# A change to a kernel

A Trainium2 kernel in raw Bass. Each change is traced through the code before it is run; then its result is given, and at the end why.

## The inputs

From the reference program:

~~~python
kernel_name = 'mk_decoder_preln_d1_seqx_r4_9ad3fe'
~~~

The reference program's inputs, by name, type and shape:

~~~text
x: float32 [16, 128, 256]
ctx_1024: float32 [16, 128, 256]
L0_attn_latent_w: float32 [256, 72]
L0_attn_latent_b: float32 [72]
L0_attn_Wd_w: float32 [16, 256, 72]
L0_attn_Wd_b: float32 [16, 72]
L0_attn_out_w: float32 [1152, 256]
L0_attn_out_b: float32 [256]
L0_xattn_w: float32 [1, 1, 256]
L0_xattn_u: float32 [1, 1, 256]
L0_ffn_router_w: float32 [8, 256]
L0_ffn_w_gate: float32 [8, 512, 256]
L0_ffn_w_up: float32 [8, 512, 256]
L0_ffn_w_down: float32 [8, 256, 512]
~~~

## The kernel

This version passes the check below. Parts that the changes do not touch are left out, as marked.

~~~python
import numpy as np
import concourse.bass as bass
from concourse import mybir
from contextlib import ExitStack
B, T, C = 16, 128, 256
H, L = 16, 72
NE, F = 8, 512
GB = 4
NG = B // GB
NU = NG * 16
EPS = 1e-5
TN = B * T
# ... lines 13 to 15 left out
PHASES = [-(-(2 * n - NE * (TW - 1)) // TW) for n in (TN * 3 // 4, TN * 7 // 8)] + [NT]
NX = 4
SHARE, SHARE_TILES = 0.9, 4.0
# ... lines 19 to 28 stand in the diff
    order = []
    def emit(*step):
        order.append(step)
# ... lines 32 to 42 left out
    def own(it, *locks):
        while any(st[k] for k in locks):
            yield -1
        for k in locks:
            st[k] = True
        r = yield from it
        for k in locks:
            st[k] = False
        return r
# ... lines 52 to 60 left out
    def ln1_stats(g):
        yield from stats(1, g, 0, GB)
        ln1.add(g)
# ... lines 64 to 99 left out
    def stage_a(g):
        yield from own(a_norm(g), "norm")
        yield from a_kv(g)
# ... lines 103 to 190 left out
    def plan(i):
        emit("p1", i)
        yield 2.0
        emit("p2", i)
        planned.add(i)
        yield 2.0
    def stage_e(g, b0, nb):
        while g + b0 // 2 > 0 and g + b0 // 2 - 1 not in xd:
            yield -1
        yield from own(e_ln2(g, b0, nb), "norm")
        yield
        yield from e_sig(g, b0, nb)
        yield from rest(5)
        emit("out", g, b0, nb)
# ... lines 205 to 219 stand in the diff
            now[0] += 1
            credit[0] = min(credit[0] + st["share"], st["share"] + 0.1)
            for i, parts_ in enumerate(beside):
                while credit[0] > 0 and parts_ and parts_[0][0] <= n and wake[i] <= now[0]:
                    c = next(parts_[0][1], "end")
                    if c == "end":
                        parts_.pop(0)
                    elif c is not None and c < 0:
                        wake[i] = now[0] - c
                    else:
                        credit[0] -= c or 0.6
    def finish(n, until):
        st["rush"] = True
        while not until():
            assert any(p and p[0][0] <= n for p in beside)
            for i, parts_ in enumerate(beside):
                if parts_ and parts_[0][0] <= n and next(parts_[0][1], "end") == "end":
                    parts_.pop(0)
# ... lines 238 to 251 stand in the diff
            if phase(j) in planned:
# ... lines 253 to 274 stand in the diff
        if 2 <= n < NU + 2:
            emit("Y", n - 2)
        turn(n, 2)
        if n == NU:
# ... lines 279 to 288 left out
    st.update(quick=True, pace=PACE_TILES, share=SHARE_TILES, gap=GAP_TILES)
    fetched = [3]
# ... lines 291 to 297 stand in the diff
            emit("ltk", fetched[0])
# ... lines 299 to 307 left out
    split_w(0, 1)
# ... lines 309 to 315 stand in the diff
        beside_turn(j + 3)
# ... lines 317 to 335 left out
    def wait_ge(self, sem, value):
        if value > self.met.get(id(sem), 0):
            self.met[id(sem)] = value
            self.eng.wait_ge(sem, value)
def build(nc, x, ctxin, lw, lb, wd, wdb, ow, ob, xw, xu, rw, wf, out, xs, xd):
# ... lines 341 to 346 left out
    ORDER = schedule()
# ... lines 348 to 353 left out
    def nth(*s):
        return place[s]
    def before(name, at):
        return sum(s[0] == name for s in ORDER[:at])
    ctx = ExitStack()
    with ctx:
        def sb(name, shape, dt=fp32, stack=ctx):
            return stack.enter_context(nc.sbuf_tensor(name, shape, dt))
        def sem(name):
            return ctx.enter_context(nc.semaphore(name))
        X = sb("X", [128, B, C])
# ... lines 365 to 367 left out
        arena = sb("arena", [128, 3072])
# ... lines 369 to 375 left out
        SL = sb("SL", [128, NG, 2, GB], i32)
# ... lines 377 to 402 stand in the diff
        xnTs = [xnTa, xnTb]
        WF = [sb(f"WF{i}", [128, 2, 3072], f32r) for i in range(2)]
        WR = [arena, sb("WR1", [128, 3072])]
# ... lines 406 to 410 left out
        Y = [sb(f"Y{i}", [128, 2, C]) for i in range(2)]
        P = [ctx.enter_context(nc.psum_tensor(f"P{i}", [128, 512], fp32)) for i in range(6)]
        PO = ctx.enter_context(nc.psum_tensor("PO", [128, 2, 512], fp32))
        QB, SB, PTB, YB, TR = P[0], [P[1], P[2]], P[3], P[4], P[5]
        GP, UP, TG = [P[0], P[1]], [P[2], P[3]], P[4]
        off = [0]
        def piece(n):
            off[0] += n
            return small[:, off[0] - n:off[0]]
# ... lines 420 to 426 left out
        rs2 = piece(4)
        nr = piece(4)
        mr = piece(4)
        NM = [piece(4) for _ in range(2)]
# ... lines 431 to 437 stand in the diff
        rwf = piece(16)
        rt = piece(14 * 32).rearrange("p (n b e) -> p n b e", n=14, e=NE)
        io = piece(32).rearrange("p (b e) -> p b e", e=NE)
        ios = piece(32).rearrange("p (b e) -> p b e", e=NE)
        obf = piece(256)
        RUN = piece(NE)
        ecap = piece(NE)
        jio = piece(NT)
        big = piece(NT * NE).rearrange("p (j e) -> p j e", e=NE)
        big2 = piece(NT * NE).rearrange("p (j e) -> p j e", e=NE)
# ... lines 448 to 455 stand in the diff
        pad = EX[:, 3, 0:144].rearrange("p (a c) -> p a c", c=2)
# ... lines 457 to 470 left out
        s_x = [sem(f"x_loaded{g}") for g in range(NG)]
        s_small, s_wd, s_ow, s_ctx = sem("small_loaded"), sem("wd_loaded"), sem("ow_loaded"), sem("ctx_loaded")
        s_fill = sem("padding_filled")
        s_cpool, s_cact, s_cdve = sem("pool_constants"), sem("act_constants"), sem("dve_constants")
        s_zero, s_d0, s_padset, s_rowset = sem("arena_zeroed"), sem("d0_filled"), sem("padding_set"), sem("zero_row_set")
        s_vown, s_gown = sem("dve_own"), sem("pool_own")
# ... lines 477 to 488 stand in the diff
        s_nr, s_sig, s_ex, s_x2p, s_x2d = sem("half_rstd"), sem("gate"), sem("gated"), sem("x2_by_pool"), sem("x2_by_dve")
        s_lg, s_lgc, s_r2, s_rexp, s_rank, s_run, s_slot, s_wgt = (sem(n) for n in (
            "logits", "logits_copied", "choices", "gate_exps", "ranks", "run_counts", "slots", "weights"))
        s_pe_, s_pr = sem("plan_experts"), sem("plan_rows")
        s_xd = [sem(f"xd_stored{i}") for i in range(5)]
        s_sc = [sem(f"slots_scattered{i}") for i in range(5)]
        s_out = [sem(f"x2_stored{i}") for i in range(5)]
        s_tk = [sem(f"tokens_loaded{i}") for i in range(4)]
        s_wf = [[sem(f"w_loaded{i}_{k}") for k in range(3)] for i in range(2)]
        s_xg = [sem(f"rows_gathered{i}") for i in range(NX)]
        s_whi, s_wlo = [sem(f"w_hi{k}") for k in range(3)], [sem(f"w_lo{k}") for k in range(3)]
        s_tg, s_gthi, s_gtlo = sem("rows_transposed"), sem("gt_hi"), sem("gt_lo")
        s_up, s_silu, s_h, s_hrhi, s_hrlo = sem("gate_up"), sem("silu"), sem("hidden"), sem("hr_hi"), sem("hr_lo")
        s_dn, s_y, s_acc = sem("down"), sem("y_ready"), sem("y_added")
        POOLC = {n: i + 1 for i, n in enumerate(("ident", "mask", "iota", "ut", "ones"))}
        IDX = len(POOLC) + NG + 2
        ACTC = {n: i + 1 for i, n in enumerate(("lw", "identr", "mask", "ut", "onem", "onr", "ob", "ew", "eu", "wd"))}
        DVEC = {n: i + 1 for i, n in enumerate(("lw", "ob", "wdb", "ios", "ecap", "jio", "run", "wd"))}
# ... lines 507 to 514 stand in the diff
            name, a = s[0], s[1:]
            if name in ("tx", "kt", "w1", "wb", "r3") or (name == "va" and a[1] == 0) or (name == "lg" and a[3] == 0):
                tr_free[s] = last
            if name == "tx":
                last = (s_txlo if a[0] == 1 else s_xt3, xt_count(*s))
# ... lines 520 to 526 stand in the diff
                last = (s_wk, nth(*s))
            elif name == "lgc":
# ... lines 529 to 537 stand in the diff
                x2_at[a[0], a[2]] = (s_x2d if a[3] else s_x2p, x2_count[who])
            elif name == "nmb":
                xn_free[a[0], a[1], a[2]] = last_xn
# ... lines 541 to 563 stand in the diff
            for k in range(2):
                e.dma_start(xs.rearrange("(a p r) c -> a p (r c)", a=2, p=128)[k], EX[:, 3, 0:144]).then_inc(s_fill, 16)
# ... lines 566 to 577 stand in the diff
                lo, hi = GB * g + b0, GB * g + b0 + nb
                e.dma_start(ov[:, lo:hi, :], X[:, lo:hi, :]).then_inc(s_out[g + b0 // 2], 16)
            def store_xn(g, b0, nb):
                sp.wait_ge(s_xn, 2 * nth("xn", 3, g, b0, nb - 2))
                r0 = T * (GB * g + b0)
                e.dma_start(xd[r0:r0 + T * nb, :].rearrange("(b t) c -> t b c", t=T), XN[:, b0:b0 + nb, :]).then_inc(s_xd[g + b0 // 2], 16)
            def load_w(j, k):
# ... lines 585 to 591 stand in the diff
                    sp.wait_ge(s_wsum, 5 * total["wa"])
                if j > 1:
                    sp.wait_ge(s_whi[k], j - 1)
                    sp.wait_ge(s_wlo[k], j - 1)
                v = e.value_load(PI[0:1, j:j + 1], min_val=0, max_val=NE - 1)
                e.dma_start(WR[i][:, a:b], wf[bass.ds(v, 1), :, a:b].rearrange("a p n -> (a p) n")).then_inc(s_wf[i][k], 16)
            def load_tk(j):
                sp.wait_ge(s_pr, phase(j) + 1)
                for i in range(3 + phase(j)):
                    sp.wait_ge(s_sc[i], SCATTERS[i])
                sp.wait_ge(s_fill, 48)
                if j > 3:
                    sp.wait_ge(s_tk[j % 4], 16 * (j // 4))
                v = e.value_load(PI[0:1, NT + j:NT + j + 1], min_val=0, max_val=NE * CAP - TW)
                e.dma_start(TK[:, j, :, :], xs[bass.ds(v, TW), :].rearrange("(p a) c -> p a c", a=2)).then_inc(s_tk[j % 4], 16)
# ... lines 607 to 612 stand in the diff
                    store_xn(*a)
# ... lines 614 to 617 left out
            sp.wait_ge(s_acc, 32 * NT)
            for i in range(5):
                sp.wait_ge(s_sc[i], SCATTERS[i])
                sp.wait_ge(s_out[i], 16)
                sp.wait_ge(s_xd[i], 16)
        def tensor_program(e):
            pe = Waits(e)
            def mm3(o, lt, rt_, start, stop, skip=False):
                for n, (a, b) in enumerate(((0, 0), (0, 1), (1, 0))):
                    r = e.matmul(o, lt(a), rt_(b), start=start and n == 0, stop=stop and n == 2, skip_group_check=skip)
                return r
# ... lines 629 to 638 left out
            def keys(g):
                xnT = xnTs[g % 2]
                pe.wait_ge(s_txlo, xt_count("tx", 1, g, 0, GB, 1))
                pe.wait_ge(s_cact, ACTC["lw"])
                pe.wait_ge(s_cdve, DVEC["lw"])
                tr_wait("kt", g)
                for k in range(2):
                    p = mm3(TR[0:L, :], lambda a: Lw[:, a, k, :], lambda a: xnT[:, a, k, :], k == 0, k == 1)
                p.then_inc(s_kt, 1)
            def values(g, h):
                xnT = xnTs[g % 2]
                if h == 0:
                    tr_wait("va", g, h)
                for b in (2 * h, 2 * h + 1):
                    for k in range(2):
# ... lines 654 to 713 stand in the diff
                tr_wait("w1", g, k)
                for b in range(GB):
                    p = e.transpose(TR[:, 128 * b:128 * b + 128], CX[:, b, 128 * k:128 * k + 128], ident[:, :])
# ... lines 717 to 731 left out
            def ranks(g, b0, nb):
# ... lines 733 to 736 left out
                for b in range(1, nb + 1):
                    for b_ in range(b):
                        z = b == nb and b_ == b - 1
                        p = e.matmul(TR[:, NE * b:NE * b + NE], onem[:, :], Mr[:, b_, :], start=False, stop=z, skip_group_check=True)
                p.then_inc(s_rank, 1)
            def transpose_rows(j):
                pe.wait_ge(s_xg[j % NX], 32 * (j // NX + 1))
# ... lines 744 to 750 stand in the diff
                p.then_inc(s_tg, 1)
            def gate_up(j, n):
# ... lines 753 to 755 left out
                u = 2 * j + n
# ... lines 757 to 763 stand in the diff
                    pe.wait_ge(s_wlo[k0], j + 1)
# ... lines 765 to 769 left out
            def down(j):
                dn = WF[j % 2][:, :, 2048:3072].rearrange("p a (f d) -> p a f d", f=4)
                O = PO[:, j % 2, :]
# ... lines 773 to 775 left out
                if j < 2:
                    pe.wait_ge(s_add, total["add"])
# ... lines 778 to 812 left out
        def scalar_program(e):
# ... lines 814 to 830 left out
            def normalise(kind, g, b0, q):
# ... lines 832 to 839 left out
                else:
                    ac.wait_ge(s_cact, ACTC["onr"])
                for b in (q, q + 1):
                    e.activation(XN[:, b0 + b, :], X[:, GB * g + b0 + b, :], ACT.Identity, bias=nm[:, b:b + 1], scale=mvy[:, b:b + 1]).then_inc(s_xn, 1)
            def xt_hi(kind, g, b0, nb, k):
                c = slice(128 * b0, 128 * (b0 + nb))
                ac.wait_ge(s_tx, nth("tx", kind, g, b0, nb, k))
                if kind == 1:
                    if g >= 2:
                        ac.wait_ge(s_q, q_upto(g - 2))
# ... lines 850 to 897 stand in the diff
                ac.wait_ge(s_d0, 1)
# ... lines 899 to 902 left out
            def ctx_cur(g, k):
                ac.wait_ge(s_wexp, nth("w2", g, k))
                ac.wait_ge(s_cact, ACTC["eu"])
                e.activation(cuv, epv, ACT.Copy, scale=xus[:, k:k + 1]).then_inc(s_wcu, 1)
            def ctx_cur_v(g, k):
                ac.wait_ge(s_evv, nth("w4", g, k))
                e.activation(cwv, evv, ACT.Copy, scale=xus[:, k:k + 1]).then_inc(s_wcw, 1)
            def wkv_out(g, k):
                ac.wait_ge(s_wb, nth("wb", g, k))
                ac.wait_ge(s_fill, 48)
                if g >= 2:
                    ac.wait_ge(s_ex, nth(*[s for s in ORDER if s[0] == "x2" and s[1] == g - 2][-1]))
                e.activation(WK[g % 2][:, :, 128 * k:128 * k + 128], trv, ACT.Copy, scale=0.5).then_inc(s_wk, 1)
            def gate(g, b0, b):
# ... lines 917 to 922 left out
                for b_ in (b, b + 1):
                    e.activation(EX[:, b_, :], X[:, GB * g + b_, :], ACT.Tanh, bias=mr[:, b_ - b0:b_ - b0 + 1], scale=nr[:, b_ - b0:b_ - b0 + 1]).then_inc(s_sig, 1)
# ... lines 925 to 929 left out
            def w_hi(j, k):
# ... lines 931 to 937 stand in the diff
                    ac.wait_ge(s_up, 4 * (j - 1))
                e.activation(WF[i][:, 0, a:b], WR[i][:, a:b], ACT.Copy).then_inc(s_whi[k], 1)
            def rows_hi(j):
                ac.wait_ge(s_tg, j + 1)
                ac.wait_ge(s_up, 4 * (j - 1))
                e.activation(GT[j % 2][:, 0, :, :], TG[:, :].rearrange("p (k t) -> p k t", k=2), ACT.Copy).then_inc(s_gthi, 1)
# ... lines 944 to 948 left out
            def hidden_hi(j, n):
                ac.wait_ge(s_h, 2 * j + n + 1)
                ac.wait_ge(s_dn, j - 1)
                e.activation(HR[j % 2][:, 0, 2 * n:2 * n + 2, :], HF[n][:, :].rearrange("p (f t) -> p f t", f=2), ACT.Copy).then_inc(s_hrhi, 1)
            def weigh(j):
# ... lines 954 to 957 left out
                for a_ in range(2):
                    e.activation(Y[j % 2][:, a_, :], PO[:, j % 2, C * a_:C * a_ + C], ACT.Copy, scale=TK[:, j, a_, 1:2]).then_inc(s_y, 1)
            for name, *a in ORDER:
                if name == "xn":
                    normalise(*a)
                elif name == "tx":
# ... lines 964 to 981 stand in the diff
# ... lines 982 to 1000 left out
        def rsqrt(e, done, v, y, n, finish):
# ... lines 1002 to 1010 left out
            r.then_inc(finish, 1)
        def vector_program(e):
            ve_ = Waits(e)
            own = [0]
# ... lines 1015 to 1020 left out
            def sub_lo(o, src, hi):
                return e.tensor_tensor(o, src, hi.bitcast(fp32), ALU.subtract)
            ve_.wait_ge(s_small, N_SMALL)
            ve_.wait_ge(s_cact, ACTC["lw"])
# ... lines 1025 to 1031 stand in the diff
            e.tensor_copy(ecap, pl[:, 0, :].bitcast(i32)).then_inc(s_cdve, 1)
# ... lines 1033 to 1046 stand in the diff
                    e.bn_stats(st[:, b, :], X[:, GB * g + b0 + b, :]).then_inc(s_bn, 1)
            def aggregate(kind, g, b0, nb, quick):
# ... lines 1049 to 1051 left out
                if kind > 1:
                    ve_.wait_ge(s_xn, 2 * before("xn", ORDER.index(("agg", kind, g, b0, nb, quick))))
# ... lines 1054 to 1063 left out
            def shift(kind, g, b0, nb):
                mv, y = (mv1[:, GB * g:GB * g + GB, :], rs1[:, GB * g:GB * g + GB]) if kind == 1 else (mv2, rs2)
                ve_.wait_ge(s_rstd, agg_count(kind, g, b0, nb))
                ve_.wait_ge(s_xn, 2 * before("xn", ORDER.index(("nmb", kind, g, b0, nb))))
                e.scalar_tensor_tensor(out=nm[:, 0:nb], in0=mv[:, 0:nb, 0], scalar=-1.0, in1=y[:, 0:nb], op0=ALU.mult, op1=ALU.mult).then_inc(s_nmb, 1)
            def xt_lo(kind, g, b0, nb, k):
                if kind == 1:
                    c = slice(128 * b0, 128 * (b0 + nb))
# ... lines 1072 to 1087 stand in the diff
                e.tensor_reduce(NM[n % 2], SB[n % 2][:, :].rearrange("p (h s) -> p h s", h=4), AX.X, ALU.max, negate=True).then_inc(s_max, 1)
# ... lines 1089 to 1104 stand in the diff
            def scan(g, k, i, n):
# ... lines 1106 to 1190 left out
            def plan_views(i):
                j0 = PHASES[i - 1] if i else 0
                n = PHASES[i] - j0
                nf, tl, te, one, first, m, v = (pl[0:1, i, :] for i in range(1, 8))
                eid, rs, un, tmp = (pj[0:1, i, 0:n] for i in range(1, 5))
                return j0, n, nf, tl, te, one, first, m, v, eid, rs, un, tmp
            def plan_counts(i):
                j0, n, nf, tl, te, one, first, m, v, eid, rs, un, tmp = plan_views(i)
# ... lines 1199 to 1209 left out
            def plan_tiles(i):
                j0, n, nf, tl, te, one, first, m, v, eid, rs, un, tmp = plan_views(i)
# ... lines 1212 to 1245 left out
            def hidden(j, n):
# ... lines 1247 to 1250 left out
                e.tensor_tensor(HF[n][:, :], SG[n][:, :], UP[n][:, :], ALU.mult).then_inc(s_h, 1)
            def hidden_lo(j, n):
                r = HR[j % 2][:, :, 2 * n:2 * n + 2, :]
                ve_.wait_ge(s_hrhi, 2 * j + n + 1)
                sub_lo(r[:, 1], HF[n][:, :].rearrange("p (f t) -> p f t", f=2), r[:, 0]).then_inc(s_hrlo, 1)
            for s in ORDER:
# ... lines 1257 to 1262 left out
                    shift(*a)
# ... lines 1264 to 1280 stand in the diff
                    ctx_kv(*a)
# ... lines 1282 to 1309 left out
        def gpsimd_program(e):
            po = Waits(e)
            own = [0]
# ... lines 1313 to 1443 left out
        def _(eng):
            sync_program(eng)
        @block.tensor
        def _(eng):
            tensor_program(eng)
        @block.vector
        def _(eng):
            vector_program(eng)
        @block.scalar
        def _(eng):
            scalar_program(eng)
        @block.gpsimd
        def _(eng):
            gpsimd_program(eng)
def _lay(inputs):
    g = {k: np.asarray(v) for k, v in inputs.items()}
    wg = g["L0_ffn_w_gate"].transpose(0, 2, 1).reshape(NE, 2, 128, F).transpose(0, 2, 1, 3).reshape(NE, 128, 2 * F)
    wu = g["L0_ffn_w_up"].transpose(0, 2, 1).reshape(NE, 2, 128, F).transpose(0, 2, 1, 3).reshape(NE, 128, 2 * F)
    wn = g["L0_ffn_w_down"].transpose(0, 2, 1).reshape(NE, 4, 128, C).transpose(0, 2, 1, 3).reshape(NE, 128, 4 * C)
    a = {
# ... lines 1464 to 1472 stand in the diff
        "rw": g["L0_ffn_router_w"].T.reshape(2, 128, NE).transpose(1, 0, 2).reshape(128, 2 * NE),
# ... lines 1474 to 1488 left out
~~~

## The check

Each version is built for the chip and then run in the instruction-level simulator with its race detector on. The run must end, and the outputs must be finite and agree with the reference within bounds. A version can fail by a data race, a semaphore race, a deadlock, NaN or inf, wrong values, a read of memory that it has not written, or a refusal by the build. The simulator fills memory that was never written with NaN and refuses most reads of bytes that still belong to an earlier tile. The race detector takes semaphore waits and drains, with what follows from them, as order. Queue order serves between TensorE's matmuls and transposes, except in the row-tile case below; on another engine it does not order a compute instruction's write after an earlier compute instruction's read, whatever the distance. It also counts as data races, when nothing orders them, two engines on one PSUM bank and 32-partition quadrant, reads included; two matmuls from different row tiles of one tiling mode into one bank and quadrant; and two Pool instructions in which different Q7 cores both read or both write the same 16 partitions, the cores being counted from each operand's start partition. A wait on an engine's compute instruction covers its earlier compute instructions. Most reads of SBUF or PSUM bytes last written under another tensor's name are refused, padding included.

## Change 1, to the kernel above

~~~diff
--- before.py
+++ after.py
@@ -19,10 +19,15 @@
 GAP, GAP_TILES = 5, 3
 PACE, PACE_TILES = 1.0, 0.1
 SCANS_FROM = 5
-BLOCKS = ([(g, hq, 0, GB) for g in range(3) for hq in range(4)]
-          + [(g, hq, b0, 2) for g in range(3, NG) for b0 in (0, 2) for hq in range(4)])
-UNITS = [(k, g, hq, b0 + b) for k, (g, hq, b0, nb) in enumerate(BLOCKS) for b in range(nb)]
-LAST_UNIT = {k: n for n, (k, *_) in enumerate(UNITS)}
+NQ = L // 8
+NB = 2
+NK = B // NB
+UNITS = [(b // NB, b, hq) for b in range(B) for hq in range(4)]
+PER = 4 * NB
+PARTS_Q = ((0, 2), (2, 4), (4, 6), (6, 8), (8, 9))
+PARTS_O = ((0, 3), (3, 5), (5, 7), (7, 9))
+def last_of(g):
+    return 4 * GB * (g + 1)
 def phase(j):
     return sum(j >= z for z in PHASES)
 def schedule():
@@ -205,15 +210,13 @@
         yield from own(e_ln3(g, b0, nb), "norm")
         yield from own(e_route(g, b0, nb), "route")
     def first():
-        for h in range(4):
-            emit("ow", h)
-            yield
         emit("ctx", 0)
+        yield
         ctx_in.append(0)
-    beside = [[(0, first()), (0, stage_a(1)), (0, own(ln1_stats(2), "norm")), (0, own(ln1_stats(3), "norm")), (19, stage_a(2)), (35, stage_a(3))],
-              [(19, stage_e(0, 0, GB)), (35, stage_e(1, 0, GB)),
-               (51, stage_e(2, 0, GB)), (51, plan(0)), (59, stage_e(3, 0, 2))],
-              [(NU + 3, stage_e(3, 2, 2))],
+    beside = [[(0, first()), (0, stage_a(1)), (0, own(ln1_stats(2), "norm")), (0, own(ln1_stats(3), "norm")), (18, stage_a(2)), (34, stage_a(3))],
+              [(23, stage_e(0, 0, GB)), (39, stage_e(1, 0, GB)),
+               (55, stage_e(2, 0, GB)), (55, plan(0)), (61, stage_e(3, 0, 2))],
+              [(NU + 4, stage_e(3, 2, 2))],
               [(SCANS_FROM, both_w(0)), (SCANS_FROM, both_w(1)), (1, both_w(2)), (1, both_w(3))]]
     def turn(n, k=1):
         for _ in range(k):
@@ -238,14 +241,21 @@
         st["rush"] = False
     for _ in stage_a(0):
         pass
-    for j in range(4):
-        emit("q", 0, j, j % 2)
+    for i in range(len(PARTS_Q)):
+        emit("q", 0, i)
     st.update(rush=False, quick=False)
-    q_steps = {}
-    for k in range(1, len(BLOCKS)):
-        a, b = max(0, LAST_UNIT.get(k - 2, 0)), LAST_UNIT[k - 1] - 1
-        for m, j in enumerate(range(0, 4, GB // BLOCKS[k][3])):
-            q_steps.setdefault(min(b, a + m), []).append((k, j))
+    q_steps, o_steps = {}, {}
+    for k in range(1, NK):
+        for i, at in enumerate((0, 1, 3, 4, 6)):
+            q_steps.setdefault(PER * (k - 1) + at, []).append((k, i))
+    for b in range(B):
+        for i in range(4):
+            o_steps.setdefault(4 * b + 7 + (i if b < 12 else i // 2 if b < B - 1 else 0), []).append((b, i))
+    def projections(n):
+        for b, i in o_steps.get(n, ()):
+            emit("O", b, i)
+            if i == 3 and b % 2:
+                emit("add", b // 2)
     waiting, loaded = [], [False]
     def load_w(j, k):
         if j < NT:
@@ -253,22 +263,18 @@
                 emit("lw", j, k)
             else:
                 waiting.append((j, k))
-    for n in range(NU + 3):
+    for n in range(NU + 4):
         if 2 <= n < NU + 2:
             emit("T", n - 2)
         if n < NU:
             emit("S", n)
         turn(n)
         for job in q_steps.get(n, ())[:1]:
-            emit("q", *job, 0)
+            emit("q", *job)
         turn(n)
-        if n >= 3:
-            emit("O", n - 3)
-            k = UNITS[n - 3][0]
-            if UNITS[n - 3][2] == 3 and n - 3 == LAST_UNIT[k]:
-                emit("add", BLOCKS[k][0], BLOCKS[k][2], BLOCKS[k][3])
+        projections(n)
         for job in q_steps.get(n, ())[1:]:
-            emit("q", *job, 0)
+            emit("q", *job)
         turn(n)
         if n < NU:
             emit("N", n)
@@ -291,7 +297,7 @@
     def ready(j):
         return phase(j) in planned
     def beside_turn(upto):
-        turn(NU + 3)
+        turn(NU + 4)
         while waiting and ready(waiting[0][0]):
             load_w(*waiting.pop(0))
         while fetched[0] <= min(upto, NT - 1) and ready(fetched[0]):
@@ -309,7 +315,7 @@
     emit("tg", 0)
     for j in range(NT):
         if j + 1 < NT and not ready(j + 1):
-            finish(NU + 3, lambda: ready(j + 1))
+            finish(NU + 4, lambda: ready(j + 1))
         beside_turn(j + 3)
         split_w(j + 1, 0)
         emit("up", j, 0)
@@ -377,26 +383,24 @@
         PI = sb("PI", [1, 2 * NT], i32)
         TKS = sb("TKS", [128, NG, 2, GB, 2])
         TK = sb("TK", [128, NT, 2, 2])
-        with ExitStack() as s0:
-            raw = sb("raw", [L, H * C], fp32, s0)
         cxa = sb("cxa", [128, 2048])
         CX = cxa[:, 0:1024].rearrange("p (b c) -> p b c", b=GB)
         XT3 = sb("XT3", [128, 2, 512])
-        sb("rest_of_raw", [128, 1024])
         s1 = ExitStack()
         xnTa = sb("xnTa", [128, 2, 2, 512], f32r, s1)
-        Wd = sb("Wd", [128, 2, 2, H, L], f32r, s1)
+        Wd = sb("Wd", [128, 2, 2, NQ, 128], f32r, s1)
         KT = [sb(f"KT{i}", [L, 512], fp32, s1) for i in range(2)]
-        V = [sb(f"V{i}", [128, 2, GB, L], f32r, s1) for i in range(2)]
-        Vf = sb("Vf", [128, GB, L], fp32, s1)
-        qT = [sb(f"qT{i}", [L, 4, 512], fp32, s1) for i in range(2)]
-        Ow = sb("Ow", [L, 2, H, C], f32r, s1)
+        V = [sb(f"V{i}", [128, GB, L], fp32, s1) for i in range(2)]
+        qP = sb("qP", [128, NQ, 128 * NB], fp32, s1)
+        qT = [sb(f"qT{i}", [L, H, 128 * NB], fp32, s1) for i in range(2)]
+        Ow = sb("Ow", [128, NQ, C], fp32, s1)
         Lw = sb("Lw", [128, 2, 2, L], f32r, s1)
         obr = sb("obr", [1, 2, C], f32r, s1)
         onr = sb("onr", [1, 128], f32r, s1)
         EB = [sb(f"EB{i}", [128, 4, 128], fp32, s1) for i in range(2)]
-        PT = sb("PT", [128, 2, 512], f32r, s1)
-        ZT = sb("ZT", [L, 2, 512], f32r, s1)
+        PT = [sb(f"PT{i}", [128, 512], fp32, s1) for i in range(2)]
+        ZT = [sb(f"ZT{i}", [L, 4, 128], fp32, s1) for i in range(2)]
+        zP = [sb(f"zP{i}", [128, NQ, 128], fp32, s1) for i in range(3)]
         maskr = sb("maskr", [128, 4, 128], f32r, s1)
         identr = sb("identr", [128, 128], f32r, s1)
         s1.close()
@@ -431,7 +435,7 @@
         SM = [piece(4) for _ in range(2)]
         lbc = piece(1)
         lbb = piece(L)
-        wdb_s = piece(H)
+        wdb_s = piece(NQ)
         xws = piece(2)
         xus = piece(2)
         ew = piece(2)
@@ -448,8 +452,7 @@
         pl = piece(16 * NE).rearrange("p (n e) -> p n e", e=NE)
         pj = piece(8 * NT).rearrange("p (n j) -> p n j", j=NT)
         assert off[0] <= 1794
-        rWd = arena[:, 0:2304].rearrange("p (k h l) -> p k h l", k=2, h=H)
-        rOw = raw[:, :].rearrange("p (h c) -> p h c", h=H)
+        rWd = arena[:, 0:2304].rearrange("p (k m r) -> p k m r", k=2, m=NQ)
         rLw = arena[:, 2304:2304 + 2 * L].rearrange("p (k l) -> p k l", k=2)
         mf = EX[:, 0:2, :].rearrange("p a (b s) -> p (a b) s", s=128)
         ut_f = EX[:, 2, 0:128]
@@ -477,12 +480,13 @@
         s_bn, s_ve, s_rstd, s_nmb, s_xn = sem("bn_done"), sem("var_ready"), sem("rstd_ready"), sem("shift_ready"), sem("xn_ready")
         s_tx, s_txhi, s_txlo, s_xt3 = sem("xn_transposed"), sem("xt_hi"), sem("xt_lo"), sem("xt3_ready")
         s_kt, s_kth = sem("keys"), sem("keys_ready")
-        s_va, s_vf, s_vhi, s_vlo = sem("values"), sem("values_biased"), sem("values_hi"), sem("values_lo")
-        s_owhi, s_owlo = sem("ow_hi"), sem("ow_lo")
-        s_q, s_qt = sem("queries"), sem("queries_ready")
+        s_va, s_v = sem("values"), sem("values_ready")
+        s_q, s_qp = sem("queries"), sem("queries_biased")
+        s_qd = [sem(f"queries_by_head{i}") for i in range(2)]
         s_S, s_max, s_exp, s_rcp, s_prob = sem("scores"), sem("row_max"), sem("exps"), sem("row_rcp"), sem("probs")
-        s_T, s_pthi, s_ptlo = sem("probs_transposed"), sem("pt_hi"), sem("pt_lo")
-        s_Y, s_zthi, s_ztlo = sem("mixed"), sem("zt_hi"), sem("zt_lo")
+        s_T, s_pt = sem("probs_transposed"), sem("pt_ready")
+        s_Y, s_z = sem("mixed"), sem("zt_ready")
+        s_zd = [sem(f"z_packed{i}") for i in range(2)]
         s_O, s_add = sem("projected"), sem("x1_added")
         s_w1, s_wexp, s_evv, s_wcu, s_wcw = sem("ctx_transposed"), sem("ek"), sem("ekv"), sem("cur_k"), sem("cur_kv")
         s_scan, s_wsum, s_wrcp, s_wb, s_wk = sem("scans"), sem("wkv_sums"), sem("wkv_rcp"), sem("wkv_transposed"), sem("wkv_ready")
@@ -507,8 +511,7 @@
         N_SMALL = 8 * 16
         tr_free, last = {}, None
         xn_free, last_xn = {}, None
-        bn_count, sig_before, heads = {}, {}, {}
-        q_heads = 0
+        sig_before = {}
         x2_count = {"p": 0, "d": 0}
         x2_at = {}
         for at, s in enumerate(ORDER):
@@ -520,7 +523,7 @@
             elif name == "kt":
                 last = (s_kth, nth(*s))
             elif name == "vb":
-                last = (s_vf, nth(*s))
+                last = (s_v, nth(*s))
             elif name == "w1":
                 last = (s_evv, nth(*s))
             elif name == "wb":
@@ -529,9 +532,6 @@
                 last = (s_lgc, nth(*s))
             elif name == "r3":
                 last = (s_run, nth(*s))
-            elif name == "q":
-                q_heads += GB // BLOCKS[a[0]][3]
-                heads[s] = q_heads
             elif name == "x2":
                 who = "d" if a[3] else "p"
                 x2_count[who] += 1
@@ -541,23 +541,23 @@
                 last_xn = a
             elif name == "nr":
                 sig_before[s] = before("sig", at)
-        def q_done(k):
-            return max(v for s, v in heads.items() if s[1] == k)
-        def last_of(g):
-            return 1 + max(n for n, u in enumerate(UNITS) if u[1] == g)
+        def q_tiles(k, i):
+            return NQ * k + PARTS_Q[i][1]
+        def q_bank(k, i):
+            return YB if k == 0 and i % 2 else QB
         def q_upto(g):
-            return max(nth(*s) for s in heads if BLOCKS[s[1]][0] == g)
+            return max(nth(*s) for s in ORDER if s[0] == "q" and s[1] // 2 == g)
         def sync_program(e):
             sp = Waits(e)
             x_load = lambda g: e.dma_start(X[:, GB * g:GB * g + GB, :], xv[:, GB * g:GB * g + GB, :]).then_inc(s_x[g], 16)
             x_load(0)
             for dst, src in ((lbc[0:L, :], lb.rearrange("(l a) -> l a", a=1)),
                              (lbb, lb.rearrange("(a l) -> a l", a=1).broadcast_to([128, L])),
-                             (wdb_s[0:L, :], wdb), (xws, xw), (xus, xu), (rwf, rw),
+                             (wdb_s, wdb), (xws, xw), (xus, xu), (rwf, rw),
                              (obf[0:1, :], ob.rearrange("(a c) -> a c", a=1)), (rLw, lw)):
                 e.dma_start(dst, src).then_inc(s_small, 16)
             e.dma_start(rWd, wd).then_inc(s_wd, 16)
-            e.dma_start(rOw, ow).then_inc(s_ow, 16)
+            e.dma_start(Ow[:, :, :], ow).then_inc(s_ow, 16)
             for g in range(1, NG):
                 x_load(g)
             sp.wait_ge(s_padset, 2)
@@ -566,12 +566,23 @@
             sp.wait_ge(s_rowset, 1)
             e.dma_start(xd[TN:TN + 1, :], WK[0][0:1, 0, :]).then_inc(s_fill, 16)
             def load_ctx(g):
-                if g == 0:
-                    sp.wait_ge(s_owhi, 4)
-                    sp.wait_ge(s_owlo, 4)
-                else:
+                if g:
                     sp.wait_ge(s_w1, nth("w1", g - 1, 1))
                 e.dma_start(CX, cv[:, GB * g:GB * (g + 1), :]).then_inc(s_ctx, 16)
+            def queries_by_head(k, i):
+                sp.wait_ge(s_qp, q_tiles(k, i))
+                if k > 1:
+                    sp.wait_ge(s_S, PER * (k - 1))
+                for m in range(*PARTS_Q[i]):
+                    e.dma_start(qT[k % 2][8 * m:8 * m + 8, :, :], qP[:, m, :]).then_inc(s_qd[k % 2], 16)
+            def pack_z(n):
+                _, b, hq = UNITS[n]
+                sp.wait_ge(s_z, n + 1)
+                if b > 2:
+                    sp.wait_ge(s_O, 4 * (b - 2))
+                for j in range(4):
+                    o = 8 * (4 * hq + j)
+                    e.dma_start(zP[b % 3][o:o + 8, :, :], ZT[n % 2][:, j, :]).then_inc(s_zd[n % 2], 16)
             def store_x2(g, b0, nb):
                 for b in range(b0, b0 + nb, 2):
                     sp.wait_ge(*x2_at[g, b])
@@ -585,7 +596,7 @@
                 i, (a, b) = j % 2, PARTS[k]
                 sp.wait_ge(s_pe_, phase(j) + 1)
                 if i:
-                    sp.wait_ge(s_O, NU)
+                    sp.wait_ge(s_O, 4 * B)
                 else:
                     sp.wait_ge(s_wb, total["wb"])
                     sp.wait_ge(s_scan, 4 * total["w5"])
@@ -607,6 +618,10 @@
             for name, *a in ORDER:
                 if name == "ctx":
                     load_ctx(*a)
+                elif name == "q":
+                    queries_by_head(*a)
+                elif name == "Y":
+                    pack_z(*a)
                 elif name == "out":
                     store_x2(*a)
                 elif name == "xd":
@@ -654,60 +669,59 @@
                         p = mm3(TR[:, L * b:L * b + L], lambda a: xnT[:, a, k, 128 * b:128 * b + 128],
                                 lambda a: Lw[:, a, k, :], k == 0, k == 1)
                 p.then_inc(s_va, 1)
-            def queries(k, j0, alt):
-                g, hq, b0, nb = BLOCKS[k]
-                W, xnT, Q = 128 * nb, xnTs[g % 2], YB if alt else QB
+            def queries(k, i):
+                g = k // 2
+                xnT, bank = xnTs[g % 2], q_bank(k, i)
                 pe.wait_ge(s_cact, ACTC["wd"])
                 pe.wait_ge(s_cdve, DVEC["wd"])
                 pe.wait_ge(s_txlo, xt_count("tx", 1, g, 0, GB, 1))
-                same = [v for s, v in heads.items() if s[3] == alt and v < heads["q", k, j0, alt]]
-                if same:
-                    pe.wait_ge(s_qt, max(same))
-                c = slice(128 * b0, 128 * b0 + W)
-                for m, j in enumerate(range(j0, j0 + GB // nb)):
+                if k or i > 1:
+                    pe.wait_ge(s_qp, q_tiles(k, i - 1) if k and i else q_tiles(0, i - 2) if i else q_tiles(k - 1, len(PARTS_Q) - 1))
+                c = 256 * (k % 2)
+                for m in range(*PARTS_Q[i]):
+                    o = 256 * (m - PARTS_Q[i][0])
                     for k_ in range(2):
-                        p = mm3(Q[0:L, W * m:W * m + W], lambda a: Wd[:, a, k_, 4 * hq + j, :], lambda a: xnT[:, a, k_, c], k_ == 0, k_ == 1)
+                        p = mm3(bank[:, o:o + 256], lambda a: Wd[:, a, k_, m, :], lambda a: xnT[:, a, k_, c:c + 256], k_ == 0, k_ == 1)
                 p.then_inc(s_q, 1)
             def scores(n):
-                kb, g, hq, b = UNITS[n]
-                i, S, k_ = kb % 2, SB[n % 2], KT[g % 2]
-                c = 128 * (b - BLOCKS[kb][2])
+                k, b, hq = UNITS[n]
+                g, S = b // GB, SB[n % 2]
+                c, r = 128 * (b % NB), 128 * (b % GB)
                 pe.wait_ge(s_cact, ACTC["mask"])
                 pe.wait_ge(s_exp, 4 * (n - 1))
                 e.matmul(S[:, :], identr[:, :], maskr[:, :, :].rearrange("p a b -> p (a b)"), start=True, stop=False, skip_group_check=True)
-                pe.wait_ge(s_qt, q_done(kb))
+                pe.wait_ge(s_qd[k % 2], 16 * NQ * (k // 2 + 1))
                 pe.wait_ge(s_kth, nth("kt", g))
                 for j in range(4):
-                    p = e.matmul(S[:, 128 * j:128 * j + 128], qT[i][:, j, c:c + 128], k_[:, 128 * b:128 * b + 128],
+                    p = e.matmul(S[:, 128 * j:128 * j + 128], qT[k % 2][:, 4 * hq + j, c:c + 128], KT[g % 2][:, r:r + 128],
                                  start=False, stop=True, skip_group_check=True)
                 p.then_inc(s_S, 1)
             def transpose_probs(n):
                 pe.wait_ge(s_prob, n + 1)
-                pe.wait_ge(s_ptlo, n)
+                pe.wait_ge(s_pt, n)
                 for j in range(4):
                     p = e.transpose(PTB[:, 128 * j:128 * j + 128], EB[n % 2][:, j, :], ident[:, :])
                 p.then_inc(s_T, 1)
             def mix(n):
-                _, g, hq, b = UNITS[n]
-                v = V[g % 2]
-                pe.wait_ge(s_ptlo, n + 1)
-                pe.wait_ge(s_vlo, nth("vb", g))
-                if n == 0:
-                    pe.wait_ge(s_qt, q_done(0))
-                pe.wait_ge(s_ztlo, n)
-                mm3(YB[0:L, :], lambda a: v[:, a, b, :], lambda a: PT[:, a, :], True, True).then_inc(s_Y, 1)
-            def project(n):
-                k, g, hq, b = UNITS[n]
-                o = PO[:, b // 2, 256 * (b % 2):256 * (b % 2) + 256]
-                if hq == 0:
+                _, b, hq = UNITS[n]
+                g = b // GB
+                pe.wait_ge(s_pt, n + 1)
+                pe.wait_ge(s_v, nth("vb", g))
+                pe.wait_ge(s_z, n)
+                pe.wait_ge(s_qp, q_tiles(0, 4))
+                e.matmul(YB[0:L, :], V[g % 2][:, b % GB, :], PT[n % 2][:, :], start=True, stop=True).then_inc(s_Y, 1)
+            def project(b, i):
+                o = PO[:, b // 2 % 2, 256 * (b % 2):256 * (b % 2) + 256]
+                if i == 0:
+                    pe.wait_ge(s_ow, 16)
                     pe.wait_ge(s_cdve, DVEC["ob"])
-                    pe.wait_ge(s_add, before("add", ORDER.index(("O", n))))
+                    pe.wait_ge(s_add, b // 2 - 1)
+                    for j in range(2):
+                        pe.wait_ge(s_zd[j], 64 * (2 * b + 2))
                     for a in range(2):
-                        e.matmul(o, onr[:, :], obr[:, a, :], start=a == 0 and b % 2 == 0, stop=False, skip_group_check=True)
-                pe.wait_ge(s_ztlo, n + 1)
-                pe.wait_ge(s_owlo, hq + 1)
-                for j in range(4):
-                    p = mm3(o, lambda a: ZT[:, a, 128 * j:128 * j + 128], lambda a: Ow[:, a, 4 * hq + j, :], False, j == 3, skip=True)
+                        e.matmul(o, onr[:, :], obr[:, a, :], start=a == 0, stop=False)
+                for m in range(*PARTS_O[i]):
+                    p = e.matmul(o, zP[b % 3][:, m, :], Ow[:, m, :], start=False, stop=m == NQ - 1)
                 p.then_inc(s_O, 1)
             def transpose_ctx(g, k):
                 pe.wait_ge(s_ctx, 16 * (g + 1))
@@ -744,7 +758,7 @@
                 if j:
                     pe.wait_ge(s_gtlo, j)
                 else:
-                    pe.wait_ge(s_ztlo, NU)
+                    pe.wait_ge(s_z, NU)
                 for k in range(2):
                     for a in range(2):
                         p = e.transpose(TG[:, 256 * k + 128 * a:256 * k + 128 * a + 128], XG[j % NX][:, a, 128 * k:128 * k + 128], ident[:, :])
@@ -757,7 +771,7 @@
                 pe.wait_ge(s_gtlo, j + 1)
                 if u < 2:
                     pe.wait_ge(s_exp, 4 * NU)
-                    pe.wait_ge(s_ptlo, NU)
+                    pe.wait_ge(s_pt, NU)
                 pe.wait_ge(s_silu, u - 1)
                 pe.wait_ge(s_h, u - 1)
                 for bank, m, k0 in ((GP[n], gate, 0), (UP[n], up, 1)):
@@ -850,48 +864,30 @@
                     e.activation(xnTs[g % 2][:, 0, k, c], TR[:, c], ACT.Copy).then_inc(s_txhi, 1)
                 else:
                     ac.wait_ge(s_lg, before("lg", ORDER.index(("tx", kind, g, b0, nb, k))))
-                    ac.wait_ge(s_owhi, 4)
-                    ac.wait_ge(s_owlo, 4)
                     e.activation(XT3[:, k, c], TR[:, c], ACT.Copy).then_inc(s_xt3, 1)
-            def kv_free(g):
+            def copy_keys(g):
+                ac.wait_ge(s_kt, nth("kt", g))
                 if g >= 2:
                     ac.wait_ge(s_S, last_of(g - 2))
-                    ac.wait_ge(s_Y, last_of(g - 2))
-            def copy_keys(g):
-                ac.wait_ge(s_kt, nth("kt", g))
-                kv_free(g)
                 e.activation(KT[g % 2][:, :], TR[0:L, :], ACT.Identity, bias=lbc[0:L, :]).then_inc(s_kth, 1)
-            def values_hi(g):
-                ac.wait_ge(s_vf, nth("vb", g))
-                kv_free(g)
-                e.activation(V[g % 2][:, 0], Vf[:, :, :], ACT.Copy).then_inc(s_vhi, 1)
-            def ow_hi(h):
-                ac.wait_ge(s_ow, 16)
-                e.activation(Ow[:, 0, 4 * h:4 * h + 4, :], rOw[:, 4 * h:4 * h + 4, :], ACT.Copy).then_inc(s_owhi, 1)
-            def copy_queries(k, j0, alt):
-                g, hq, b0, nb = BLOCKS[k]
-                W, Q = 128 * nb, YB if alt else QB
-                ac.wait_ge(s_q, nth("q", k, j0, alt))
+            def copy_queries(k, i):
+                ac.wait_ge(s_q, nth("q", k, i))
                 ac.wait_ge(s_cdve, DVEC["wdb"])
-                if k >= 2:
-                    ac.wait_ge(s_S, LAST_UNIT[k - 2] + 1)
-                for m, j in enumerate(range(j0, j0 + GB // nb)):
-                    h = 4 * hq + j
-                    e.activation(qT[k % 2][:, j, 0:W], Q[0:L, W * m:W * m + W], ACT.Identity, bias=wdb_s[0:L, h:h + 1]).then_inc(s_qt, 1)
+                if k:
+                    ac.wait_ge(s_qd[(k - 1) % 2], 16 * NQ * ((k - 1) // 2 + 1))
+                for m in range(*PARTS_Q[i]):
+                    o = 256 * (m - PARTS_Q[i][0])
+                    e.activation(qP[:, m, :], q_bank(k, i)[:, o:o + 256], ACT.Identity, bias=wdb_s[:, m:m + 1]).then_inc(s_qp, 1)
             def exps(n):
                 S, i = SB[n % 2], n % 2
                 ac.wait_ge(s_max, n + 1)
                 ac.wait_ge(s_T, n - 1)
                 for j in range(4):
                     e.activation(EB[i][:, j, :], S[:, 128 * j:128 * j + 128], ACT.Exp, bias=NM[i][:, j:j + 1], accum_out=SM[i][:, j:j + 1]).then_inc(s_exp, 1)
-            def probs_hi(n):
+            def copy_probs(n):
                 ac.wait_ge(s_T, n + 1)
-                ac.wait_ge(s_Y, n)
-                e.activation(PT[:, 0, :], PTB[:, :], ACT.Copy).then_inc(s_pthi, 1)
-            def mixed_hi(n):
-                ac.wait_ge(s_Y, n + 1)
-                ac.wait_ge(s_O, n)
-                e.activation(ZT[:, 0, :], YB[0:L, :], ACT.Copy).then_inc(s_zthi, 1)
+                ac.wait_ge(s_Y, n - 1)
+                e.activation(PT[n % 2][:, :], PTB[:, :], ACT.Copy).then_inc(s_pt, 1)
             def ctx_exp(g, k):
                 n = nth("w1", g, k)
                 ac.wait_ge(s_w1, n)
@@ -931,7 +927,7 @@
                 i, (a, b) = j % 2, PARTS[k]
                 ac.wait_ge(s_wf[i][k], 16 * (j // 2 + 1))
                 if j < 2:
-                    ac.wait_ge(s_O, NU)
+                    ac.wait_ge(s_O, 4 * B)
                 elif k == 2:
                     ac.wait_ge(s_dn, j - 1)
                 else:
@@ -964,18 +960,12 @@
                     xt_hi(*a)
                 elif name == "kt":
                     copy_keys(*a)
-                elif name == "vb":
-                    values_hi(*a)
-                elif name == "ow":
-                    ow_hi(*a)
                 elif name == "q":
                     copy_queries(*a)
                 elif name == "S":
                     exps(*a)
                 elif name == "T":
-                    probs_hi(*a)
-                elif name == "Y":
-                    mixed_hi(*a)
+                    copy_probs(*a)
                 elif name == "w1":
                     ctx_exp(*a)
                 elif name == "w2":
@@ -1025,7 +1015,7 @@
             sub_lo(Lw[:, 1], rLw, Lw[:, 0]).then_inc(s_cdve, 1)
             ve_.wait_ge(s_cact, ACTC["ob"])
             sub_lo(obr[:, 1, :], obf[0:1, :], obr[:, 0, :]).then_inc(s_cdve, 1)
-            e.tensor_scalar(wdb_s[0:L, :], wdb_s[0:L, :], 0.25, None, ALU.mult).then_inc(s_cdve, 1)
+            e.tensor_scalar(wdb_s, wdb_s, 0.25, None, ALU.mult).then_inc(s_cdve, 1)
             ve_.wait_ge(s_cpool, POOLC["iota"])
             e.tensor_copy(ios, io.bitcast(i32)).then_inc(s_cdve, 1)
             ve_.wait_ge(s_cpool, IDX)
@@ -1033,14 +1023,14 @@
             e.tensor_copy(jio, pj[:, 0, :].bitcast(i32)).then_inc(s_cdve, 1)
             e.tensor_copy(RUN, pl[:, 0, :].bitcast(i32)).then_inc(s_cdve, 1)
             ve_.wait_ge(s_cact, ACTC["wd"])
-            flat = lambda a: a.rearrange("p k h l -> p (k h l)")
+            flat = lambda a: a.rearrange("p k m r -> p (k m r)")
             e.scalar_tensor_tensor(out=flat(Wd[:, 1]), in0=flat(rWd), scalar=0.25, in1=flat(Wd[:, 0].bitcast(fp32)),
                                    op0=ALU.mult, op1=ALU.subtract).then_inc(s_cdve, 1)
             def bn(kind, g, b0, q):
                 if kind == 1:
                     ve_.wait_ge(s_x[g], 16)
                 elif kind == 2:
-                    ve_.wait_ge(s_add, nth("add", g, b0, 4 if g < NG - 1 else 2))
+                    ve_.wait_ge(s_add, 2 * g + (b0 + q) // 2 + 1)
                 else:
                     ve_.wait_ge(*x2_at[g, b0 + q])
                 for b in (q, q + 1):
@@ -1072,16 +1062,12 @@
                     dst = xnTs[g % 2]
                     ve_.wait_ge(s_txhi, xt_count("tx", kind, g, b0, nb, k))
                     sub_lo(dst[:, 1, k, c], TR[:, c], dst[:, 0, k, c]).then_inc(s_txlo, 1)
-            def values_lo(g):
-                n = nth("vb", g)
-                ve_.wait_ge(s_va, 2 * n)
-                e.tensor_tensor(Vf[:, :, :], TR[:, 0:GB * L].rearrange("p (b l) -> p b l", b=GB),
-                                lbb.unsqueeze(1).broadcast_to([128, GB, L]), ALU.add).then_inc(s_vf, 1)
-                ve_.wait_ge(s_vhi, n)
-                sub_lo(V[g % 2][:, 1], Vf[:, :, :], V[g % 2][:, 0]).then_inc(s_vlo, 1)
-            def ow_lo(h):
-                ve_.wait_ge(s_owhi, h + 1)
-                sub_lo(Ow[:, 1, 4 * h:4 * h + 4, :], rOw[:, 4 * h:4 * h + 4, :], Ow[:, 0, 4 * h:4 * h + 4, :]).then_inc(s_owlo, 1)
+            def copy_values(g):
+                ve_.wait_ge(s_va, 2 * nth("vb", g))
+                if g >= 2:
+                    ve_.wait_ge(s_Y, last_of(g - 2))
+                e.tensor_tensor(V[g % 2][:, :, :], TR[:, 0:GB * L].rearrange("p (b l) -> p b l", b=GB),
+                                lbb.unsqueeze(1).broadcast_to([128, GB, L]), ALU.add).then_inc(s_v, 1)
             def row_max(n):
                 ve_.wait_ge(s_S, n + 1)
                 ve_.wait_ge(s_exp, 4 * (n - 1))
@@ -1089,16 +1075,14 @@
             def row_rcp(n):
                 ve_.wait_ge(s_exp, 4 * (n + 1))
                 e.reciprocal(SM[n % 2], SM[n % 2]).then_inc(s_rcp, 1)
-            def probs_lo(n):
-                ve_.wait_ge(s_pthi, n + 1)
-                sub_lo(PT[:, 1, :], PTB[:, :], PT[:, 0, :]).then_inc(s_ptlo, 1)
-            def mixed_lo(n):
-                ve_.wait_ge(s_zthi, n + 1)
-                sub_lo(ZT[:, 1, :], YB[0:L, :], ZT[:, 0, :]).then_inc(s_ztlo, 1)
-            def add_x1(g, b0, nb):
-                v = X[:, GB * g + b0:GB * g + b0 + nb, :].rearrange("p (a b) c -> p a (b c)", b=2)
-                ve_.wait_ge(s_O, 1 + max(n for n, u in enumerate(UNITS) if u[1] == g and b0 <= u[3] < b0 + nb))
-                e.tensor_tensor(v, PO[:, b0 // 2:(b0 + nb) // 2, :], v, ALU.add).then_inc(s_add, 1)
+            def copy_mixed(n):
+                ve_.wait_ge(s_Y, n + 1)
+                ve_.wait_ge(s_zd[n % 2], 64 * (n // 2))
+                e.tensor_copy(ZT[n % 2][:, :, :], YB[0:L, :].rearrange("p (h t) -> p h t", h=4)).then_inc(s_z, 1)
+            def add_x1(i):
+                v = X[:, 2 * i:2 * i + 2, :].rearrange("p b c -> p (b c)")
+                ve_.wait_ge(s_O, 8 * (i + 1))
+                e.tensor_tensor(v, PO[:, i % 2, :], v, ALU.add).then_inc(s_add, 1)
             def ctx_kv(g, k):
                 ve_.wait_ge(s_wexp, nth("w1", g, k))
                 e.tensor_tensor(evv, trv, epv, ALU.mult).then_inc(s_evv, 1)
@@ -1264,17 +1248,13 @@
                 elif name == "tx":
                     xt_lo(*a)
                 elif name == "vb":
-                    values_lo(*a)
-                elif name == "ow":
-                    ow_lo(*a)
+                    copy_values(*a)
                 elif name == "S":
                     row_max(*a)
                 elif name == "N":
                     row_rcp(*a)
-                elif name == "T":
-                    probs_lo(*a)
                 elif name == "Y":
-                    mixed_lo(*a)
+                    copy_mixed(*a)
                 elif name == "add":
                     add_x1(*a)
                 elif name == "w1":
@@ -1464,9 +1444,9 @@
         "x": g["x"], "ctxin": g["ctx_1024"],
         "lw": g["L0_attn_latent_w"].reshape(2, 128, L).transpose(1, 0, 2),
         "lb": g["L0_attn_latent_b"],
-        "wd": g["L0_attn_Wd_w"].reshape(H, 2, 128, L).transpose(2, 1, 0, 3),
-        "wdb": g["L0_attn_Wd_b"].T,
-        "ow": g["L0_attn_out_w"].reshape(H, L, C).transpose(1, 0, 2),
+        "wd": g["L0_attn_Wd_w"].reshape(H, 2, 128, NQ, 8).transpose(2, 1, 3, 4, 0).reshape(128, 2, NQ, 128),
+        "wdb": g["L0_attn_Wd_b"].reshape(H, NQ, 8).transpose(2, 0, 1).reshape(128, NQ),
+        "ow": g["L0_attn_out_w"].reshape(128, NQ, C),
         "ob": g["L0_attn_out_b"],
         "xw": g["L0_xattn_w"].reshape(2, 128).T,
         "xu": g["L0_xattn_u"].reshape(2, 128).T,
~~~

### Trace

1. The hunks, in order.
- Constants: `NQ` = 9, `NB` = 2, `NK` = 8, `PER` = 8; `UNITS[n]` = (k, b, hq) with n = 4b + hq.
- Schedule: no "ow" steps; `q_steps`, `o_steps`, `projections`; loop to `NU + 4`.
- SBUF: `raw` and `rest_of_raw` go; new `qP`, `zP[3]`, `PT[2]`, `ZT[2]`; `V`, `qT`, `Ow`, `Wd` reshaped; `wdb_s` 16 to 9 columns.
- Semaphores: `s_v`, `s_qp`, `s_qd[2]`, `s_pt`, `s_z`, `s_zd[2]`.
- Sync: `Ow` loaded directly; `queries_by_head`, `pack_z` (SBUF to SBUF); `load_w` waits `s_O` 64.
- Tensor: `queries` into QB/YB, `scores`, `mix`, `project` into `PO`.
- Scalar: `copy_queries`, `copy_probs`. Vector: `copy_values`, `copy_mixed`, `add_x1`, `bn` count.
- `_lay`: `wd`, `wdb`, `ow` relaid.

2. Layout of q. `wd` becomes [p, k, m, r, h], so output partition is 16r + h and l = 8m + r; `wdb` has row 16r + h too. The DMA reads `qP[:, m, :]` (128 × 256) into `qT[8m:8m+8, :, :]` (8 × 16 × 256). Flat order puts partition 16r + h at row 8m + r, head h, which `scores` reads as `qT[:, 4*hq+j, c:c+128]`. The indices agree. How the builder treats unequal shapes is not printed and the Trainium skill does not say.

3. Layout of z. `ZT[:, j, :]` (72 × 128) goes to `zP[o:o+8, :, :]` (8 × 9 × 128), o = 8h. Row l lands at partition 8h + l//9, slot l%9. `ow.reshape(128, NQ, C)` has row 9p + m = 72h + 9r + m = 72h + l. The contraction pairs up correctly, and 16 heads fill all 128 partitions.

4. q order and counts. Offsets 0, 1, 3, 4, 6 put all five parts of block k before ("S", 8k). `s_q`: one per part; `s_qp`: 9 per block; `s_qd[k%2]`: 144 per block. `scores` waits 144·(k//2+1): 144 at k = 0 and 1, 288 at k = 2, 576 at k = 7, each a full count. Can block k+2's DMAs fill block k's count? They wait `s_S >= 8(k+1)`, after all scores of block k. `copy_queries` of block k+1 waits block k's count; block k+2's DMAs wait `s_qp` from later scalar copies. Both waiters come first. `qP` reuse is closed by that same `s_qd` wait.

5. QB and YB. For k = 0, part 2 waits `q_tiles(0,0)` = 2 (QB), part 3 waits 4 (YB), part 4 waits 6 (QB). For k = 1, part 0 waits 9, part i waits the previous part's copies. `mix` waits `q_tiles(0, 4)` = 9 before writing YB, and `s_z >= n` for the vector read. No bank is shared unordered.

6. PT, PTB, V, KT. `transpose_probs(n)` waits `s_pt >= n`; `copy_probs(n)` waits `s_Y >= n-1`, mix(n-2), the last reader of `PT[n%2]`. `copy_values` waits `s_Y >= 16(g-1)`; `copy_keys` keeps `s_S`. The removed `Vf` stage leaves no reader behind.

7. `s_zd`. `pack_z(n)` adds 64 to `s_zd[n%2]`. `copy_mixed(n)` waits 64·(n//2): n = 2 waits 64, the DMAs of pack 0; n = 63 waits 1984. Pack n itself waits `s_z >= n+1`, so it follows. `project(b, 0)` waits 64·(2b+2) on both: b = 0 gives 128, packs 0, 2 and 1, 3. Do later packs on those semaphores precede the wait? ("O", 0, 0) is in iteration 7, before ("Y", 5); ("Y", 4) came in iteration 6. So pack 4 is not ordered behind the tensor engine's wait for `s_zd[0] >= 128`.

8. Can pack 4's increments meet that wait? Pack 4 waits `s_z >= 5`, raised by `copy_mixed(4)`, which itself waited `s_zd[0] >= 128`. So every increment of pack 4 follows the semaphore having reached 128 by packs 0 and 2 alone. Pack 5 likewise follows `copy_mixed(5)`, waiting `s_zd[1] >= 128`. For general b, pack 4b+4 follows 64·(2b+2). The Trainium skill, page "DMA: Bandwidth & Descriptors", warns of two DMAs in flight filling one count; here the later group is issued only after the earlier full count, so the value has one set of sources.

9. `zP` reuse. `pack_z` for b = 3 waits `s_O >= 4`: ("O", 0, 3) is in iteration 10, ("Y", 12) in 14. For b = 15, `s_O >= 52`: ("O", 12, 3) in iteration 56, ("Y", 60) in 62. "O" steps stay in order of b, so counts match and no cycle forms on the sync queue.

10. `PO`. Batch b writes bank b//2 % 2, columns 256·(b%2). `start=a == 0` now holds for odd b as well. The Trainium skill, page "PSUM — Partial Sum Buffer", says such a matmul clears the bank's bits, not its data. Batch 0's group ends at iteration 10, batch 1 starts at 11; for b = 12, 14 the parts end earlier still; b = 15 runs at 67, inside `range(68)`. The even group is closed, and its data survives for `add_x1`. Bank reuse: b = 4 waits `s_add >= 1`, add 0, emitted at iteration 14. `add_x1(i)` waits 8(i+1), while the tensor engine writes the other bank; b = 2i+4 waits i+1.

11. `bn` kind 2 waits 2g + (b0+q)//2 + 1. Group 0 needs add 1 at iteration 22, stage from 23. Group 1: add 3 at 38, from 39. Group 2: add 5 at 54, from 55. (3,0,2): count 7, add 6 at 4·13+7+1 = 60, from 61. (3,2,2): add 7 at 67; the stage has threshold 68, met by `turn(NU + 4)`. The lines under `if n == NU:` are left out.

12. stage_a(2) from 18, stage_a(3) from 34. `copy_values(2)` needs `s_Y >= 16`: ("Y", 15) is in iteration 17. `xt_hi` waits `q_upto(0)`, block 1, emitted by iteration 6. First need: ("q", 4, 0) at iteration 24 waits `s_txlo` of group 2, six iterations after the start. On the vector queue ("tx", 1, 2, ...) must precede anything depending on that matmul, or the run hangs. The pace of `a_norm` is left out. Before the change the gap was 19 to about 31, so this margin shrank. Group 1 is less tight: ("q", 2, 0) at iteration 8, with stage_a(1) starting near 0.

13. Space, bytes per partition. Removed: `raw` 16384 (aliased under `cxa`, `XT3`, `rest_of_raw`), `rest_of_raw` 4096, `Vf` 1152, half of `V` 2304, half of `Ow` 32768 to 9216. `qT` grows 16384 to 32768; `qP` adds 9216, `zP` 13824; `Wd`, `PT`, `ZT` equal. Inside `s1`: −1152 − 2304 − 23552 + 16384 + 9216 + 13824 = +12416; outside −4096. The second-phase tensors `WF` 49152, `WR1` 12288 and others reuse that range, and the full total cannot be formed from the printed lines.

14. Aliasing of `s1`. `load_w` (i = 1) and `w_hi` wait `s_O >= 64`, the last project, which waited `s_zd` 2048 on both and so follows every pack, mix and score. Removing `rest_of_raw` shifts both phases equally. The allocations of `GT` and `HR` are left out; the changed offsets may place them over `zP` or `Ow`, read until iteration 67. `transpose_rows(0)` precedes `GT` writes and sits after the projects in tensor order, covering `rows_hi`. `XG` gathers are not printed. The dropped `s_owhi`/`s_owlo` waits in `load_ctx` and `xt_hi` guarded only `raw`; the one in `project` guarded `Ow` and is replaced by the wait on `s_ow`.

15. Weighing. No printed line gives a certain fault. Possible ones, in order met: refusal for space or for the unequal DMA shapes; a hang from the shortened stage_a lead; a race of unseen second-phase writes with `zP`. The riskiest new access is `project` reading `zP`, closed by `pe.wait_ge(s_zd[j], 64 * (2 * b + 2))` together with the wait in `copy_mixed`. The forecast is a pass, with moderate confidence.

Verdict before the run: it passes the check (chance of passing: 62 in 100).

### Result

The version passed the check. It also gave the right result on a Trainium2 chip.

## Why change 1 passed

A near version failed with a data race:

~~~text
PsumBankConflict: PSUM bank conflict (core 0): Activation READ(P0) and the earlier PE WRITE(P0) both use PSUM bank 0, partitions 0-31, and nothing orders them: the earlier instruction is PE instruction #50 and engine Activation is only synchronized with PE instructions through #44.
Prior Instruction I-2196 :  PE Matmult out=[dt.float32@P0_set:[[512, 128], [1, 256]]] in=[dt.float32r@xnTa_set+512:[[2048, 128], [1, 256]], dt.float32r@Wd_set+3584:[[4608, 128], [1, 128]]] start_tensor_calc=False stop_tensor_calc=True tile_size=(128, 128) tile_position=(0, 0)  update:S[queries]++1
[cut]
~~~

From that version to this one (the hunks that bear on the fault; 2 others are left out):

~~~diff
--- before.py
+++ after.py
@@ -25,4 +25,5 @@
 UNITS = [(b // NB, b, hq) for b in range(B) for hq in range(4)]
 PER = 4 * NB
+PARTS_Q = ((0, 2), (2, 4), (4, 6), (6, 8), (8, 9))
 PARTS_O = ((0, 3), (3, 5), (5, 7), (7, 9))
 def last_of(g):
@@ -541,4 +542,8 @@
             elif name == "nr":
                 sig_before[s] = before("sig", at)
+        def q_tiles(k, i):
+            return NQ * k + PARTS_Q[i][1]
+        def q_bank(k, i):
+            return YB if k == 0 and i % 2 else QB
         def q_upto(g):
             return max(nth(*s) for s in ORDER if s[0] == "q" and s[1] // 2 == g)
@@ -664,14 +670,17 @@
                                 lambda a: Lw[:, a, k, :], k == 0, k == 1)
                 p.then_inc(s_va, 1)
-            def queries(k, m):
-                g, n = k // 2, nth("q", k, m)
-                xnT = xnTs[g % 2]
+            def queries(k, i):
+                g = k // 2
+                xnT, bank = xnTs[g % 2], q_bank(k, i)
                 pe.wait_ge(s_cact, ACTC["wd"])
                 pe.wait_ge(s_cdve, DVEC["wd"])
                 pe.wait_ge(s_txlo, xt_count("tx", 1, g, 0, GB, 1))
-                pe.wait_ge(s_qp, n - 2)
-                o, c = 256 * (n % 2), 256 * (k % 2)
-                for k_ in range(2):
-                    p = mm3(QB[:, o:o + 256], lambda a: Wd[:, a, k_, m, :], lambda a: xnT[:, a, k_, c:c + 256], k_ == 0, k_ == 1)
+                if k or i > 1:
+                    pe.wait_ge(s_qp, q_tiles(k, i - 1) if k and i else q_tiles(0, i - 2) if i else q_tiles(k - 1, len(PARTS_Q) - 1))
+                c = 256 * (k % 2)
+                for m in range(*PARTS_Q[i]):
+                    o = 256 * (m - PARTS_Q[i][0])
+                    for k_ in range(2):
+                        p = mm3(bank[:, o:o + 256], lambda a: Wd[:, a, k_, m, :], lambda a: xnT[:, a, k_, c:c + 256], k_ == 0, k_ == 1)
                 p.then_inc(s_q, 1)
             def scores(n):
@@ -700,4 +709,5 @@
                 pe.wait_ge(s_v, nth("vb", g))
                 pe.wait_ge(s_z, n)
+                pe.wait_ge(s_qp, q_tiles(0, 4))
                 e.matmul(YB[0:L, :], V[g % 2][:, b % GB, :], PT[n % 2][:, :], start=True, stop=True).then_inc(s_Y, 1)
             def project(b, i):
@@ -861,11 +871,12 @@
                     ac.wait_ge(s_S, last_of(g - 2))
                 e.activation(KT[g % 2][:, :], TR[0:L, :], ACT.Identity, bias=lbc[0:L, :]).then_inc(s_kth, 1)
-            def copy_queries(k, m):
-                n = nth("q", k, m)
-                ac.wait_ge(s_q, n)
+            def copy_queries(k, i):
+                ac.wait_ge(s_q, nth("q", k, i))
                 ac.wait_ge(s_cdve, DVEC["wdb"])
                 if k:
                     ac.wait_ge(s_qd[(k - 1) % 2], 16 * NQ * ((k - 1) // 2 + 1))
-                e.activation(qP[:, m, :], QB[:, 256 * (n % 2):256 * (n % 2) + 256], ACT.Identity, bias=wdb_s[:, m:m + 1]).then_inc(s_qp, 1)
+                for m in range(*PARTS_Q[i]):
+                    o = 256 * (m - PARTS_Q[i][0])
+                    e.activation(qP[:, m, :], q_bank(k, i)[:, o:o + 256], ACT.Identity, bias=wdb_s[:, m:m + 1]).then_inc(s_qp, 1)
             def exps(n):
                 S, i = SB[n % 2], n % 2
~~~

The most exposed place is PSUM bank 0 (`QB` = `P[0]`), written by `queries` on TensorE and read by `copy_queries` on ScalarE. The deciding rule is stated by the check and by the Trainium skill, page "PSUM — Partial Sum Buffer": two engines on one bank and quadrant collide even at different columns.

The near version alternated halves, `o = 256 * (n % 2)`, and waited only `pe.wait_ge(s_qp, n - 2)`. Matmul group n could write one half of `QB` while the copy of n − 1 read the other. The message shows this: an Activation read of P0, synchronized through PE #44, against PE write #50, six matmuls later (two `mm3` calls), at column 0. The reader's line is cut, but the write's operand `Wd_set+3584` = 2304 + 1152 + 128 is tile m = 1, so #44 ends tile 0 and the read is the copy of tile 0.

Here a part writes its two tiles (one in the last part) into one bank, increments `s_q` once, and is then copied. The next writer of that bank waits for all those copies: `q_tiles(k, i - 1)`, `q_tiles(0, i - 2)` or `q_tiles(k - 1, len(PARTS_Q) - 1)`. Only block 0 overlaps, through `q_bank` alternating `QB` and `YB`: its parts 2, 3, 4 wait 2, 4, 6, and block 1 starts after 9. `mix` waits `q_tiles(0, 4)` = 9 before reusing `YB`. By that page the near version could also collide on a chip (not run).

The trace in hindsight. The forecast was right. Step 5 decided it: its waits 2, 4, 6 and 9, with the grouping into parts and the second bank, separate this version from the near one, though step 15 ranked `zP` riskier.

Step 13 is false in "half of `Ow` 32768 to 9216": 9216 is not half; the drop is 23552, the figure its sum used, so +12416 holds. Step 12 is false in "19 to about 31": the old schedule put group 2's first query step (block 8) at iteration `LAST_UNIT[6]` = 27, so the lead shrank from eight iterations to six.

Steps 2, 11, 12, 13 and 14 rested on left-out lines or unprinted builder behaviour. The pass settles them for this check: the unequal-shape DMAs built, space sufficed, `stage_a` caused no hang, and no race with `zP` was reported. The chip run gave the right result separately.

To carry over. When a change packs several matmul outputs into one PSUM bank, check that each TensorE write waits for every earlier ScalarE or VectorE read of that bank, not only of its own columns; overlap of write and copy on the same partitions needs a second bank.
